# A change to a kernel

A Trainium2 kernel in raw Bass. Each change is traced through the code before it is run; then its result is given, and at the end why.

## The inputs

The reference program's inputs, by name, type and shape:

~~~text
L0_attn_hidden: float32 [4, 512, 256]
L0_attn_time_decay: float32 [256]
L0_attn_time_first: float32 [256]
L0_attn_time_mix_key: float32 [1, 1, 256]
L0_attn_time_mix_value: float32 [1, 1, 256]
L0_attn_time_mix_receptance: float32 [1, 1, 256]
L0_attn_Wk: float32 [256, 256]
L0_attn_Wv: float32 [256, 256]
L0_attn_Wr: float32 [256, 256]
L0_attn_Wo: float32 [256, 256]
L0_ffn_w_router: float32 [16, 256]
L0_ffn_w_gate: float32 [16, 256, 256]
L0_ffn_w_up: float32 [16, 256, 256]
L0_ffn_w_down: float32 [16, 256, 256]
~~~

## The kernel

This version passes the check below. Parts that the changes do not touch are left out, as marked.

~~~python
import concourse.bass as bass
from concourse import mybir
from contextlib import ExitStack
BATCH, SEQ, D = 4, 512, 256
E, TOPK = 16, 4
P = 128
C = D // P
TOK = BATCH * SEQ
T = TOK // P
TB = SEQ // P
ROWS = TOK * TOPK
UNIT = 2 * P
LEVELS = ROWS // (E * P)
NEED = LEVELS * E // 2
MORE = 3 * 16
FIRST = NEED + 2
LAG = 6
LEAVING = 2 * (NEED + LAG - FIRST)
NP = NEED + MORE // 2
BLOCKS = (NP - FIRST) // 2
PLACE = TOK + P
IDLE = LEVELS
IDLE_ROW = E * PLACE + LEVELS * P
ODD = 2 * E * PLACE
GROUPS = T // 2
LN_EPS = 1e-5
NEG_INF = -1e38
AHEAD_MAX = 34.5
assert LEVELS == 4 and NEED == 32 and C == 2 and NP % 2 == 0
def rwkv_times_moe(nc, x_in, vec_in, wkT_in, wvT_in, wrT_in, woT_in, wrouT_in, wgu_in, wd_in, out):
    f32, i32 = mybir.dt.float32, mybir.dt.int32
    f16 = mybir.dt.float16
    ALU = mybir.AluOpType
    ACT = mybir.ActivationFunctionType
    X = mybir.AxisListType.X
    places = IDLE_ROW + IDLE * P
    x_rows = nc.dram_tensor("x_rows", [places, D], f32, kind="Internal").ap()
    y_rows = nc.dram_tensor("y_rows", [places, D], f32, kind="Internal").ap()
    x_v = x_in.rearrange("b (t p) d -> p b t d", p=P)
    out_order = lambda a: a.rearrange("b (t p) d -> p (b t) d", p=P)
    out_v = out_order(out)
    y_bits = y_rows.bitcast(i32)
    ctx = ExitStack()
    with ctx:
        def sb(name, shape, dt=f32):
            return ctx.enter_context(nc.sbuf_tensor(name, shape, dt))
        def sem(name):
            return ctx.enter_context(nc.semaphore(name))
        wdn = sb("wdn", [P, C, E, D])
        wgu = sb("wgu", [P, E, C, 2 * D])
        kv = sb("kv", [P, 2, C, TOK])
        kT, vT = kv[:, 0], kv[:, 1]
        y4 = kv[:, :, :, :].rearrange("p a c n -> p (a c) n")
        rT = sb("rT", [P, C, TOK])
        woT = sb("woT", [P, C, D])
        ident = sb("ident", [P, P])
        vec = sb("vec", [P, 5 * C])
        decay = sb("decay", [P, C])
# ... lines 59 to 66 left out
        XG = 4
        XNT = C * BATCH * (SEQ + 1)
        MIXN = C * SEQ
        RINGS = 4
        arena = sb("arena", [P, XNT + 6 * MIXN + 3 * C * D + 2 * D])
        at = [0]
        def carve(n):
            at[0] += n
            return arena[:, at[0] - n:at[0]]
        xnT = carve(XNT).rearrange("p (c b s) -> p c b s", c=C, b=BATCH)
        mix = [[carve(MIXN).rearrange("p (c s) -> p c s", c=C) for _ in range(3)] for _ in range(2)]
        wT = [carve(C * D).rearrange("p (c n) -> p c n", c=C) for _ in range(3)]
        at[0] = 0
        xg_own = carve(2 * 2 * D).rearrange("p (b j n) -> p b j n", b=2, j=2)
        xTg = carve(2 * C * UNIT).rearrange("p (b c t) -> p b c t", b=2, c=C)
        sg = carve(2 * C * UNIT).rearrange("p (b n) -> p b n", b=2)
        xg_mid = carve(2 * 2 * D).rearrange("p (b j n) -> p b j n", b=2, j=2)
        hT = carve(2 * C * UNIT).rearrange("p (b h t) -> p b h t", b=2, h=C)
        ysb = carve(2 * 2 * D).rearrange("p (b j n) -> p b j n", b=2, j=2)
        mrun = carve(SEQ + 1)
        num = carve(SEQ + 1)
        den = carve(SEQ + 1)
        args = carve(3 * SEQ).rearrange("p (a s) -> p a s", a=3)
        ta = carve(SEQ)
        tb = carve(SEQ)
        xre = carve(RINGS * 2 * D).rearrange("p (q n) -> p q n", q=RINGS)
        xg = [xg_own[:, 0], xg_own[:, 1], xg_mid[:, 0], xg_mid[:, 1]]
        assert len(xg) == XG
        wrou = sb("wrou", [P, C, E])
        x_sb = wgu[:, E - LEVELS:E].rearrange("p e c n -> p (e c n)").rearrange("p (t n) -> p t n", n=D)
        LATE = RINGS * 2 * D
        late = sb("late", [P, LATE])
        acc = late[:, :].rearrange("p (q n) -> p q n", q=RINGS)
        lgT = vT[0:E, 1, :].rearrange("e (b s) -> e b s", b=BATCH)
        scr_of = [wgu[:, E - 2 * LEVELS:E - LEVELS].rearrange("p e c n -> p (e c n)")]
        scr_at, scr_end = [0], [T * D]
        def scratch(*shape):
            n = 1
            for s in shape:
                n *= s
            v = scr_of[0][:, scr_at[0]:scr_at[0] + n]
            scr_at[0] += n
            assert scr_at[0] <= scr_end[0]
            if len(shape) == 1:
                return v
            names = "abc"[:len(shape)]
            return v.rearrange(f"p ({' '.join(names)}) -> p {' '.join(names)}", **dict(zip(names, shape)))
        stats = scratch(T, 6)
        mv = scratch(T, 2)
        veps, rstd, nbias = (scratch(T) for _ in range(3))
        mhalf = scratch(TB)
        cgt = scratch(T)
        gt, eq, pre, pos, chosen_pos, lg = (scratch(T, E) for _ in range(6))
        base = [scratch(E) for _ in range(BATCH + 1)]
        ones16 = scratch(E)
        limits, below = scratch(2, E), scratch(2, E, T)
        tiles_due, due_f = scratch(2, E), scratch(2)
        totals = scratch(E)
        ntilei, ntr = (scratch(E).bitcast(i32) for _ in range(2))
        m8, k8 = (scratch(T, 8) for _ in range(2))
        before, ones = (scratch(P // 2).bitcast(f16) for _ in range(2))
        by_expert = scratch(2, E)
        spill_end, spill = (by_expert[:, n, :] for n in range(2))
        on_diag, of_expert = scratch(2, E)[0:E], scratch(2)[0:E]
        ended = scratch(2 * MORE // 2).bitcast(f16)[0:E, :].rearrange("e (q n) -> e q n", q=2)
        iota_more, row_base, skipped = (scratch(MORE) for _ in range(3))
        leaving_rows = scratch(LEAVING)
        scr_of[0], scr_at[0], scr_end[0] = late, 0, LATE
        prob, slot, keep, z = (scratch(T, E) for _ in range(4))
        sel_flat = scratch(T * E // 2).bitcast(f16)
        sel = sel_flat.rearrange("p (t e) -> p t e", t=T)
        rsum, rinv, wsum, winv = (scratch(T) for _ in range(4))
        unmix = scratch(3 * C)
        srow = scratch(TOPK)
        endi, endf = scratch(1)[0:1].bitcast(i32), scratch(1)[0:1]
        counted = scratch(3, E)[0:1]
        most, most_due, late_f = scratch(3)[0:1], scratch(3)[0:1], scratch(1)[0:1]
        late_prod, eqs = (mix[0][w].rearrange("p c (u n) -> p (c u) n", n=TOPK * E) for w in range(2))
        wsel, coef = (mix[0][2][:, 0, n * T * E:(n + 1) * T * E].rearrange("p (t n) -> p t n", t=T) for n in range(2))
        ps = ctx.enter_context(nc.psum_tensor("ps", [P, 8, 512], f32))
        B_XT, B_G, B_HT, B_Y, B_R = 0, 1, 5, 6, 7
        XT_BANK = [B_XT, B_HT]
        LAST_Y_BANK = [(B_Y, B_XT), (B_HT, B_G)]
        XN_BANK = [(B_XT, B_Y), (B_HT, B_G + 3)]
        logits = ps[:, B_R, 0:T * E].rearrange("p (t e) -> p t e", t=T)
        LG_BANK = [B_G, B_G + 1, B_XT, B_Y]
        COUNT_BANK = [B_HT, B_XT, B_Y, B_HT]
        prefix = [ps[:, COUNT_BANK[b], 0:(TB + 1) * E].rearrange("p (t e) -> p t e", t=TB + 1) for b in range(BATCH)]
        more_ps = ps[0:1, B_R, 0:2 * MORE].rearrange("p (q n) -> p q n", q=2)
        x_in_s = [sem(f"x_in{b}") for b in range(BATCH)]
        route_in, proj_in, wo_in = sem("route_in"), sem("proj_in"), sem("wo_in")
        wgu_in_s, wdn_in = [sem(f"wgu_in{i}") for i in range(2 + E // 2)], sem("wdn_in")
        more_loaded = [sem(f"more_loaded{i}") for i in range(4)]
        zeros_ready, zeros_stored, ends_known = sem("zeros_ready"), sem("zeros_stored"), sem("ends_known")
        consts = sem("consts")
        N_CONSTS = 13
        var_ready, rstd_ready, nbias_ready = sem("var_ready"), sem("rstd_ready"), sem("nbias_ready")
        lg_psum, lg_ready, lg_copied = sem("lg_psum"), sem("lg_ready"), sem("lg_copied")
        unmix_ready, shift_ready = sem("unmix_ready"), sem("shift_ready")
        xn_ready = [sem(f"xn_ready{b}") for b in range(BATCH)]
        xnt_psum, xnt_ready = sem("xnt_psum"), sem("xnt_ready")
        zcol = sem("zcol")
        mix_ready = sem("mix_ready")
        decay_ready = sem("decay_ready")
        proj_psum, proj_out = sem("proj_psum"), sem("proj_out")
        logits_ready, z_ready, ez_ready = sem("logits_ready"), sem("z_ready"), sem("ez_ready")
        sel_ready, count_ready = sem("sel_ready"), sem("count_ready")
        place_ready, due_known = sem("place_ready"), sem("due_known")
        x_out = [sem(f"x_out{i}") for i in range(4)]
        tiles_out = sem("tiles_out")
        slots_known, weights_ready = sem("slots_known"), sem("weights_ready")
        ended_ready, more_psum, more_known = sem("ended_ready"), sem("more_psum"), sem("more_known")
        pool_turn = sem("pool_turn")
        xg_in = [sem(f"xg_in{i}") for i in range(XG)]
        y_out = [sem(f"y_out{i}") for i in range(2)]
        xt_psum, xt_ready = sem("xt_psum"), sem("xt_ready")
        gate_psum, up_psum, sg_ready, h_ready = sem("gate_psum"), sem("up_psum"), sem("sg_ready"), sem("h_ready")
        y_psum, y_ready = sem("y_psum"), sem("y_ready")
        last_y_psum, last_y_ready = sem("last_y_psum"), sem("last_y_ready")
        args_ready, exps_ready = sem("args_ready"), sem("exps_ready")
        wkv_ready = sem("wkv_ready")
        dve_step, pool_step = sem("dve_step"), sem("pool_step")
        y_in = [sem(f"y_in{i}") for i in range(RINGS)]
        y_last_in = [sem(f"y_last_in{i}") for i in range(2 * TOPK)]
        xre_in = [sem(f"xre_in{i}") for i in range(RINGS)]
        out_stored = [sem(f"out_stored{i}") for i in range(RINGS)]
        acc_ready, silu_ready, s_psum, s_ready, res_ready = (
            sem("acc_ready"), sem("silu_ready"), sem("s_psum"), sem("s_ready"), sem("res_ready"))
        ffn_times_s = sem("ffn_times_s")
        AGAIN = range(GROUPS, 2 * GROUPS - 1)
        def finished(m):
            return m + (1 if m < GROUPS - 1 else 2)
        def uses(m):
            return 1 + m // RINGS
        def ring_uses(m):
            return sum(2 if i == GROUPS - 1 else 1 for i in range(m % RINGS, m + 1, RINGS))
        def tiles_of(m):
            g = m % GROUPS
            return slice(2 * g, 2 * g + 2)
        def tiles(i):
            if i < E // 2:
                return [(2 * i % (E // 2) + j, 2 * i // (E // 2)) for j in range(2)]
            if i < E:
                return [(i, j) for j in range(2)]
            return [(2 * i % E + j, 2 * i // E) for j in range(2)]
        def experts(i):
            return tuple(e for e, _ in tiles(i))
        def rows(i, j):
            e, level = tiles(i)[j]
            return e * PLACE + level * P
        def more_spaces(i):
            return 2 * (i % 4), 2 * (i % 4) + 1
        def wait(eng, s, value):
            if not isinstance(value, int) or value > 0:
                eng.wait_ge(s, value)
        def units_used(eng):
            return (eng.value_load(used[0:1, 0:1], min_val=FIRST // 2, max_val=NP // 2),
                    eng.value_load(used[0:1, 1:2], min_val=FIRST - LAG, max_val=NP - LAG))
        def again(eng):
            return eng.value_load(used[0:1, 5:6], min_val=0, max_val=1)
        def optional(eng, blocks, body):
            def level(k):
                if k < BLOCKS:
                    with eng.If(blocks > FIRST // 2 + k):
                        body(FIRST + 2 * k)
                        body(FIRST + 2 * k + 1)
                        level(k + 1)
            level(0)
        ARGS = ("max", "keep", "new", "out")
        USES = ("num", "den", "sum")
        ENDS = ("rec0", "rec1", "end")
        US = {"max": 1.3, "keep": 0.75, "new": 0.75, "out": 1.2, "num": 2.0, "den": 1.95, "sum": 1.4, "rec0": 1.75, "rec1": 1.75, "end": 1.4}
        PIECES = BATCH * C
        WKV_STEPS = 26
        WKV_AT, EXP_AT, WKV_DONE = {}, {1: 0}, {}
# ... lines 242 to 257 left out
        MORE_AT = NEED - 5
        S_AT = {WKV_DONE[2 * (n // 2) + 1] + 3 + n % 2: n for n in range(GROUPS)}
        SUMMED_AT = {26 + m: (m,) for m in range(5)}
        GATED_AT = {28 + m: (m,) for m in range(4)}
        SILU_AT = {29 + m: m for m in range(5)}
# ... lines 263 to 265 left out
        def _(sp):
            for b in range(BATCH):
                sp.dma_start(x_sb[:, b * TB:(b + 1) * TB, :], x_v[:, b]).then_inc(x_in_s[b], 16)
            sp.dma_start(woT[:, :, :], woT_in.rearrange("(c p) n -> p c n", p=P)).then_inc(wo_in, 16)
# ... lines 270 to 281 left out
            def load(i):
                wait(sp, xt_psum, i - XG + 1)
                for j in range(2):
                    sp.dma_start(xg[i % XG][:, j, :], x_rows[rows(i, j):rows(i, j) + P, :]).then_inc(xg_in[i % XG], 16)
            def store_y(i):
                sp.wait_ge(y_ready, i + 1)
                for j in range(2):
                    sp.dma_start(y_rows[rows(i, j):rows(i, j) + P, :], ysb[:, i % 2, j, :]).then_inc(y_out[i % 2], 16)
            def tile_row(n):
                return sp.value_load(more_row[0:1, n], min_val=LEVELS * P, max_val=places - P)
            def load_more(i):
                wait(sp, xt_psum, i - XG + 1)
                for j in range(2):
                    n = LEAVING + 2 * (i - NEED) + j
                    row = tile_row(slice(n, n + 1))
                    sp.dma_start(xg[i % XG][:, j, :], x_rows[bass.ds(row, P), :]).then_inc(xg_in[i % XG], 16)
            def store_more(ready, value, par, j, row):
                sp.wait_ge(ready, value)
                sp.dma_start(y_rows[bass.ds(row, P), :], ysb[:, par, j, :]).then_inc(y_out[par], 16)
            def load_x(m):
                q = m % RINGS
                if m >= RINGS:
                    sp.wait_ge(res_ready, finished(m - RINGS))
                sp.dma_start(xre[:, q].rearrange("p (t n) -> p t n", t=2), out_order(x_in)[:, tiles_of(m)]).then_inc(xre_in[q], 16)
            def store(m):
                q = m % RINGS
                sp.wait_ge(res_ready, finished(m))
                sp.dma_start(out_v[:, tiles_of(m)], acc[:, q].rearrange("p (t n) -> p t n", t=2)).then_inc(out_stored[q], 16)
            sp.wait_ge(due_known, 1)
            for level in range(2):
                tiles_due = sp.value_load(due[0:1, level:level + 1], min_val=1, max_val=T)
                sp.wait_ge(tiles_out, tiles_due)
                if level == 0:
# ... lines 315 to 317 left out
                    load(1)
                    sp.wait_ge(mix_ready, BATCH * 3)
                    load(2)
                    load(3)
# ... lines 322 to 325 left out
            for i in range(XG, NEED):
# ... lines 327 to 331 left out
                if i == E // 2:
                    sp.wait_ge(proj_out, BATCH * 3 * C)
                    for m in range(RINGS):
                        load_x(m)
# ... lines 336 to 341 left out
            def step(i):
                load_more(i)
                for j in range(2):
                    n = 2 * (i - FIRST) + j
                    store_more(y_ready, i - LAG + 1, i % 2, j, tile_row(slice(n, n + 1)))
# ... lines 347 to 376 left out
        def _(pool):
            done = [0]
            def link(ins):
                done[0] += 1
                ins.then_inc(pool_step, 1)
                pool.wait_ge(pool_step, done[0])
            link(pool.memset(ident[:, :], 0.0))
            pool.affine_select(out=ident[:, :], in_=ident[:, :], compare_op=ALU.not_equal, fill=1.0,
                               base=0, pattern=[[-1, P]], channel_multiplier=1).then_inc(consts, 1)
            pool.memset(mhalf, -0.5).then_inc(consts, 1)
# ... lines 387 to 399 left out
            pool.wait_ge(consts, N_CONSTS)
            for b in range(BATCH):
                t = slice(b * TB, (b + 1) * TB)
                pool.wait_ge(var_ready, b + 1)
# ... lines 404 to 406 left out
            def tile_stored(t):
                pool.wait_ge(x_out[t % 4], 16 * TOPK * (t // 4 + 1))
                pool.sem_inc(tiles_out, 1)
# ... lines 410 to 419 left out
            def rows_ready(units):
                for par in range(2):
                    pool.wait_ge(y_out[par], units)
            def load_slot(q, j, t, k, done):
                at_n = (2 * q + j) * D
                pool.indirect_dma_start(out=y4[:, k, at_n:at_n + D].bitcast(i32), out_offset=None, in_=y_bits,
                                        in_offset=bass.IndirectOffsetOnAxis(ap=place[:, t, TOPK - 1 - k:TOPK - k], axis=0)
                                        ).then_inc(done, 16)
            def load_rows(m):
                q = m % RINGS
                if m < RINGS:
                    pool.wait_ge(wkv_ready, C * (q + 1))
                else:
                    pool.wait_ge(acc_ready, finished(m - RINGS))
                for j in range(2):
                    for k in range(TOPK):
                        load_slot(q, j, 2 * (m % GROUPS) + j, k, y_in[q])
# ... lines 437 to 459 left out
        def _(act):
            for dst, src in ((vec[:, :], vec_in), (wrou[:, :, :], wrouT_in.rearrange("(c p) n -> p c n", p=P))):
                act.dma_start(dst, src).then_inc(route_in, 16)
            for w, src in enumerate((wkT_in, wvT_in, wrT_in)):
                act.dma_start(wT[w], src.rearrange("(c p) n -> p c n", p=P)).then_inc(proj_in, 16)
            def load_experts(i):
                act.wait_ge(more_known, 1)
                act.wait_ge(up_psum, i - E // 2 + 1 if i < NEED + 4 else i - 3)
                for a in range(2):
                    n = 2 * (i - NEED) + a
                    expert = act.value_load(more_expert[0:1, n:n + 1], min_val=0, max_val=E - 1)
                    act.dma_start(wgu[:, more_spaces(i)[a]].rearrange("p c n -> p (c n)"),
                                  wgu_in[bass.ds(expert, 1)].rearrange("a p n -> p (a n)")).then_inc(more_loaded[i % 4], 16)
            def load_expert(e):
                act.dma_start(wgu[:, e].rearrange("p c n -> p (c n)"), wgu_in[e]).then_inc(wgu_in_s[2 + e - E // 2], 16)
            def normalise(b):
                act.wait_ge(nbias_ready, b + 1)
                for t in range(b * TB, (b + 1) * TB):
                    nc.scalar.activation(x_sb[:, t, :], x_sb[:, t, :], ACT.Identity,
                                         bias=nbias[:, t:t + 1], scale=rstd[:, t:t + 1]).then_inc(xn_ready[b], 1)
            def evac_xnt(b):
                for c in range(C):
                    act.wait_ge(xnt_psum, C * b + c + 1)
                    nc.scalar.copy(xnT[:, c, b, 1:SEQ + 1], ps[:, XN_BANK[b % 2][c], :]).then_inc(xnt_ready, 1)
            def shifted(b, w):
                act.wait_ge(xnt_ready, C * (b + 1))
                if b == 0:
                    act.wait_ge(zcol, 1)
                    act.wait_ge(unmix_ready, 1)
                if b >= 2:
                    act.wait_ge(proj_psum, ((b - 2) * 3 + w + 1) * C)
                for c in range(C):
                    ins = nc.scalar.activation(mix[b % 2][w][:, c, :], xnT[:, c, b, 0:SEQ], ACT.Copy,
                                               scale=unmix[:, w * C + c:w * C + c + 1])
                ins.then_inc(shift_ready, 1)
# ... lines 495 to 507 left out
            shifted(1, 2)
            for b in range(BATCH):
                for w in range(3):
                    for c in range(C):
                        n = (b * 3 + w) * C + c
                        act.wait_ge(proj_psum, n + 1)
                        dst = (kT, vT, rT)[w][:, c, b * SEQ:(b + 1) * SEQ]
                        src = ps[:, B_G + n % 4, :]
                        if w == 2:
                            nc.scalar.activation(dst, src, ACT.Sigmoid).then_inc(proj_out, 1)
                        else:
                            nc.scalar.copy(dst, src).then_inc(proj_out, 1)
                    if b == 1 and w == 1:
                        act.wait_ge(z_ready, 1)
                        nc.scalar.activation(prob, z, ACT.Exp).then_inc(ez_ready, 1)
                    if b + 2 < BATCH:
                        shifted(b + 2, w)
            def evac_x(i):
                act.wait_ge(xt_psum, i + 1)
                wait(act, up_psum, i - 1)
                nc.scalar.copy(xTg[:, i % 2].rearrange("p c t -> p (c t)"), ps[:, XT_BANK[i % 2], :]).then_inc(xt_ready, 1)
            def silu(i, par):
                act.wait_ge(gate_psum, i + 1)
                wait(act, h_ready, i - 1)
                nc.scalar.activation(sg[:, par], ps[:, B_G + 2 * par, :], ACT.Silu).then_inc(sg_ready, 1)
            def evac_y(i, par, scattered):
                act.wait_ge(y_psum, i + 1)
                wait(act, y_out[par], scattered)
                nc.scalar.copy(ysb[:, par].rearrange("p j n -> p (j n)"), ps[:, B_Y, :]).then_inc(y_ready, 1)
            def evac_s(n):
                act.wait_ge(s_psum, n + 1)
                nc.scalar.copy(rT[:, :, 2 * n * P:2 * (n + 1) * P], ps[:, B_R, :].rearrange("p (c s) -> p c s", c=C)).then_inc(s_ready, 1)
            def silu_acc(m):
                act.wait_ge(acc_ready, finished(m))
                nc.scalar.activation(acc[:, m % RINGS, :], acc[:, m % RINGS, :], ACT.Silu).then_inc(silu_ready, 1)
# ... lines 543 to 563 left out
            def end(i):
                if i > 1:
                    evac_y(i - 2, i % 2, 32 * ((i - 2) // 2))
                if i in S_AT:
                    evac_s(S_AT[i])
            def drain(units):
                end(units - 1)
                silu(units - 1, (units - 1) % 2)
                for n in range(2):
                    par = n % 2
                    act.wait_ge(y_out[par], 32 * (units // 2 - 1))
                    for j in range(2):
                        act.wait_ge(last_y_psum, 2 * n + j + 1)
                        nc.scalar.copy(ysb[:, par, j, :], ps[:, LAST_Y_BANK[n][j], j * D:(j + 1) * D]).then_inc(last_y_ready, 1)
            def optional_from(units):
                if units == NP:
# ... lines 580 to 591 left out
            def two_more(units):
                end(units - 1)
                begin(units)
                end(units)
                begin(units + 1)
                optional_from(units + 2)
# ... lines 598 to 605 left out
                    end(i)
            optional_from(FIRST)
            for m in range(len(SILU_AT), GROUPS - 1):
                silu_acc(m)
            for n in range(4):
                act.wait_ge(more_loaded[n], loads[n // 2])
            for j in range(2):
                act.wait_ge(acc_ready, GROUPS + j)
                a = acc[:, (GROUPS - 1) % RINGS, j * D:(j + 1) * D]
                nc.scalar.activation(a, a, ACT.Silu).then_inc(silu_ready, 1)
            with act.If(once_more > 0):
                for m in AGAIN:
                    silu_acc(m)
        @block.tensor
        def _(pe):
            def product(dst, lhsT, rhs):
                for c in range(C):
                    ins = nc.tensor.matmul(dst, lhsT(c), rhs(c), start=(c == 0), stop=(c == C - 1))
                return ins
            def transpose_xn(b):
                for c in range(C):
                    wait(pe, xnt_ready, C * (b - 2) + c + 1)
                    for t in range(TB):
                        if c == 0:
                            pe.wait_ge(xn_ready[b], t + 1)
                        ins = nc.tensor.transpose(ps[:, XN_BANK[b % 2][c], t * P:(t + 1) * P],
                                                  x_sb[:, b * TB + t, c * P:(c + 1) * P], ident[:, :])
                    ins.then_inc(xnt_psum, 1)
            def route(b):
                pe.wait_ge(xnt_ready, C * (b + 1))
                product(ps[0:E, LG_BANK[b], :], lambda c: wrou[:, c, :], lambda c: xnT[:, c, b, 1:SEQ + 1]).then_inc(lg_psum, 1)
            def logits_back(b):
                pe.wait_ge(lg_ready, b + 1)
                if b > 0:
                    pe.wait_ge(lg_copied, b)
                for t in range(TB):
                    ins = nc.tensor.transpose(logits[:, b * TB + t, :], lgT[:, b, t * P:(t + 1) * P], ident[0:E, 0:E])
                ins.then_inc(logits_ready, 1)
            pe.wait_ge(consts, N_CONSTS)
            transpose_xn(0)
            transpose_xn(1)
            pe.wait_ge(route_in, 16 * 2)
            route(0)
            transpose_xn(2)
            route(1)
            logits_back(0)
            transpose_xn(3)
            route(2)
            logits_back(1)
            route(3)
            pe.wait_ge(proj_in, 16 * 3)
            def project(b, between=lambda n: None):
                for w in range(3):
                    pe.wait_ge(mix_ready, b * 3 + w + 1)
                    for c in range(C):
                        n = (b * 3 + w) * C + c
                        wait(pe, proj_out, n - 3)
                        product(ps[:, B_G + n % 4, :], lambda h: wT[w][:, h, c * P:(c + 1) * P],
                                lambda h: mix[b % 2][w][:, h, :]).then_inc(proj_psum, 1)
                        between(w * C + c)
            def count_rows(b):
                pe.wait_ge(sel_ready, b + 1)
                for u in range(TB):
                    t = b * TB + u
                    nc.tensor.matmul(prefix[b][:, u + 1:, :], ones, sel[:, t, :].unsqueeze(1).to_broadcast([P, TB - u, E]),
                                     start=(u == 0), stop=False)
                    ins = nc.tensor.matmul(prefix[b][:, u, :], before, sel[:, t, :], start=False, stop=(u == TB - 1))
                ins.then_inc(count_ready, 1)
            def between0(n):
                if n == 0:
                    logits_back(2)
                if n == 1:
                    count_rows(1)
                if n == 3:
                    logits_back(3)
                if n == 4:
                    count_rows(2)
            def between1(n):
                if n == 1:
                    count_rows(3)
            def count_ended():
                pe.wait_ge(ended_ready, 1)
                nc.tensor.matmul(more_ps, ones[0:E, 0:1], ended, start=True, stop=True).then_inc(more_psum, 1)
            count_rows(0)
            project(0, between0)
            project(1, between1)
            project(2)
            count_ended()
            project(3)
            def transpose_x(i):
                pe.wait_ge(xg_in[i % XG], 32 * (i // XG + 1))
                wait(pe, xt_ready, i - 1)
                for c in range(C):
                    for j in range(2):
                        ins = nc.tensor.transpose(ps[:, XT_BANK[i % 2], (c * 2 + j) * P:(c * 2 + j + 1) * P],
                                                  xg[i % XG][:, j, c * P:(c + 1) * P], ident[:, :])
                ins.then_inc(xt_psum, 1)
            def gate_up(i, par, spaces):
                pe.wait_ge(xt_ready, i + 1)
                pieces = [(spaces[0], 0, UNIT)] if spaces[0] == spaces[1] else [(e, a * P, P) for a, e in enumerate(spaces)]
                for half, free, done in ((0, sg_ready, gate_psum), (1, h_ready, up_psum)):
                    wait(pe, free, i - 1)
                    for e, first, n in pieces:
                        for h in range(C):
                            at_n = half * D + h * P
                            ins = product(ps[:, B_G + 2 * par + half, h * UNIT + first:h * UNIT + first + n],
                                          lambda c: wgu[:, e, c, at_n:at_n + P],
                                          lambda c: xTg[:, par, c, first:first + n])
                    ins.then_inc(done, 1)
            def down_tile(bank, j, par, w):
                return product(ps[:, bank, j * D:(j + 1) * D], lambda h: hT[:, par, h, j * P:(j + 1) * P], w)
            def held(e):
                return lambda h: wdn[:, h, e, :]
            def chosen(n):
                e = pe.value_load(more_expert[0:1, n:n + 1], min_val=0, max_val=E - 1)
                return lambda h: wdn[:, h, bass.ds(e, 1), :].rearrange("p a n -> p (a n)")
            def down(i, par, ww):
                pe.wait_ge(h_ready, i + 1)
                wait(pe, y_ready, i)
                down_tile(B_Y, 0, par, ww[0])
                down_tile(B_Y, 1, par, ww[1]).then_inc(y_psum, 1)
            def down_last(n, i, par, ww):
                pe.wait_ge(h_ready, i + 1)
                if n == 0:
                    pe.wait_ge(y_ready, i)
                for j in range(2):
                    down_tile(LAST_Y_BANK[n][j], j, par, ww[j]).then_inc(last_y_psum, 1)
            def project_out(n):
                pe.wait_ge(wkv_ready, C * (n // 2 + 1))
                wait(pe, s_ready, n)
                for j in range(2):
                    t = 2 * n + j
                    ins = product(ps[:, B_R, j * D:(j + 1) * D], lambda c: rT[:, c, t * P:(t + 1) * P],
                                  lambda c: woT[:, c, :])
                ins.then_inc(s_psum, 1)
            more_down = {}
            def down_weights(i):
                return [held(e) for e in experts(i)] if i < NEED else more_down[i]
# ... lines 744 to 756 left out
            def gate_up_more(i):
                pe.wait_ge(more_loaded[i % 4], 32 * ((i - NEED) // 4 + 1))
                gate_up(i, i % 2, more_spaces(i))
            def end(i):
                if i == 2:
                    pe.wait_ge(wdn_in, 16)
                if i > 1:
                    down(i - 2, i % 2, down_weights(i - 2))
                if i in S_AT:
                    if S_AT[i] == 0:
                        pe.wait_ge(wo_in, 16)
                    project_out(S_AT[i])
            def drain(units):
                end(units - 1)
                gate_up_more(units - 1)
                for n in range(2):
                    down_last(n, units - 2 + n, n, down_weights(units - 2 + n))
# ... lines 774 to 787 left out
            def two_more(units):
                end(units - 1)
                begin(units)
                end(units)
                begin(units + 1)
                optional_from(units + 2)
            for i in range(FIRST):
                if i == 1:
                    pe.wait_ge(proj_out, BATCH * 3 * C)
                if i == NEED - 2:
                    pe.wait_ge(more_known, 1)
# ... lines 799 to 805 left out
        def _(dve):
            V = nc.vector
            done = [0]
            def link(ins):
                done[0] += 1
                ins.then_inc(dve_step, 1)
                dve.wait_ge(dve_step, done[0])
            def inner(a, n=E):
                return a.unsqueeze(2).to_broadcast([a.shape[0], a.shape[1], n])
            V.memset(zeros[:, :], 0.0).then_inc(zeros_ready, 1)
            V.memset(xnT[:, :, :, 0:1], 0.0).then_inc(zcol, 1)
            def statistics(first, n):
                for t in range(first, first + n):
                    ins = V.bn_stats(stats[:, t, :], x_sb[:, t, :])
                return ins
            def variances(b):
                for t in range(b * TB, (b + 1) * TB):
                    ins = V.bn_aggr(mv[:, t, :], stats[:, t, :])
                ins.then_inc(var_ready, 1)
            def mean_bias(b):
                t = slice(b * TB, (b + 1) * TB)
                dve.wait_ge(rstd_ready, b + 1)
                dve.wait_ge(var_ready, b + 1)
                V.scalar_tensor_tensor(out=nbias[:, t], in0=mv[:, t, 0], scalar=-1.0, in1=rstd[:, t],
                                       op0=ALU.mult, op1=ALU.mult).then_inc(nbias_ready, 1)
# ... lines 831 to 833 left out
            dve.wait_ge(x_in_s[1], 16)
            statistics(TB, TB // 2)
            mean_bias(0)
            link(statistics(TB + TB // 2, TB // 2))
            variances(1)
            dve.wait_ge(route_in, 16 * 2)
            V.tensor_scalar(unmix, vec[:, 2 * C:5 * C], -1.0, 1.0, ALU.mult, ALU.add).then_inc(unmix_ready, 1)
            dve.wait_ge(x_in_s[2], 16)
            statistics(2 * TB, TB // 2)
            mean_bias(1)
            link(statistics(2 * TB + TB // 2, TB // 2))
            variances(2)
            dve.wait_ge(x_in_s[3], 16)
            link(statistics(3 * TB, TB))
            variances(3)
            for b in (2, 3):
                dve.wait_ge(var_ready, b + 1)
                dve.wait_ge(rstd_ready, b + 1)
                for t in range(b * TB, (b + 1) * TB):
                    ins = V.tensor_scalar(x_sb[:, t, :], x_sb[:, t, :], mv[:, t, 0:1], rstd[:, t:t + 1],
                                          ALU.subtract, ALU.mult)
                ins.then_inc(xn_ready[b], TB)
            def mixed(b, w):
                dve.wait_ge(shift_ready, b * 3 + w + 1)
                for c in range(C):
                    ins = V.scalar_tensor_tensor(out=mix[b % 2][w][:, c, :], in0=xnT[:, c, b, 1:SEQ + 1],
                                                 scalar=vec[:, (2 + w) * C + c:(2 + w) * C + c + 1],
                                                 in1=mix[b % 2][w][:, c, :], op0=ALU.mult, op1=ALU.add)
                ins.then_inc(mix_ready, 1)
            flat = lambda a: a.rearrange("p a b -> p (a b)")
            def evac_logits(b):
                dve.wait_ge(lg_psum, b + 1)
                V.tensor_copy(lgT[:, b, :], ps[0:E, LG_BANK[b], :]).then_inc(lg_ready, 1)
            def choose(b):
                tt = slice(b * TB, (b + 1) * TB)
                dve.wait_ge(logits_ready, b + 1)
                V.tensor_copy(lg[:, tt], logits[:, tt]).then_inc(lg_copied, 1)
                dve.wait_ge(lg_copied, b + 1)
                for t in range(b * TB, (b + 1) * TB):
                    ins = V.max(m8[:, t, :], lg[:, t, :])
                link(ins)
                kth = m8[:, tt, TOPK - 1]
                V.tensor_tensor(gt[:, tt], lg[:, tt], inner(kth), ALU.is_gt)
                link(V.tensor_tensor(eq[:, tt], lg[:, tt], inner(kth), ALU.is_equal))
                V.tensor_reduce(cgt[:, tt], gt[:, tt], X, ALU.add)
                link(V.tensor_tensor_scan(flat(pre[:, tt]), flat(keep[:, tt]), flat(eq[:, tt]), 0.0, ALU.mult, ALU.add))
                link(V.tensor_tensor(pre[:, tt], pre[:, tt], inner(cgt[:, tt]), ALU.add))
                link(V.scalar_tensor_tensor(out=eq[:, tt], in0=pre[:, tt], scalar=float(TOPK), in1=eq[:, tt],
                                            op0=ALU.is_le, op1=ALU.mult))
                V.tensor_tensor(sel[:, tt], gt[:, tt], eq[:, tt], ALU.add).then_inc(sel_ready, 1)
            dve.wait_ge(consts, N_CONSTS)
            dve.wait_ge(decay_ready, 1)
            V.tensor_scalar(decay[:, :], decay[:, :], -1.0, None, ALU.mult)
            over = lambda a, n=TB: a.unsqueeze(1).to_broadcast([P, n, E])
            def places_of(b):
                tt = slice(b * TB, (b + 1) * TB)
                dve.wait_ge(count_ready, b + 1)
                V.tensor_tensor(pos[:, tt], prefix[b][:, 0:TB, :], over(base[b]), ALU.add)
                link(V.tensor_tensor(base[b + 1], prefix[b][:, TB, :], base[b], ALU.add))
                link(V.tensor_tensor(chosen_pos[:, tt], pos[:, tt], sel[:, tt], ALU.mult))
                for t in range(b * TB, (b + 1) * TB):
                    ins = V.max(k8[:, t, :], chosen_pos[:, t, :])
                link(ins)
                V.tensor_scalar(place[:, tt, :], k8[:, tt, 0:TOPK], -1.0, None, ALU.add).then_inc(place_ready, 1)
            def levels_due():
                V.tensor_scalar(row_end[:, :], base[BATCH][0:1], -1.0, None, ALU.add).then_inc(ends_known, 1)
                for level in range(2):
                    ins = V.tensor_tensor(below[0:1, level], pos[0:1].rearrange("p t e -> p e t"),
                                          limits[0:1, level].unsqueeze(2).to_broadcast([1, E, T]), ALU.is_lt)
                link(ins)
                link(V.tensor_reduce(tiles_due[0:1], below[0:1], X, ALU.add))
                link(V.tensor_reduce(due_f[0:1], tiles_due[0:1], X, ALU.max))
                V.tensor_copy(due[:, :], due_f[0:1]).then_inc(due_known, 1)
            evac_logits(0)
            mixed(0, 0)
            evac_logits(1)
            choose(0)
            mixed(0, 1)
            places_of(0)
            evac_logits(2)
            choose(1)
            mixed(0, 2)
            places_of(1)
            evac_logits(3)
            choose(2)
            mixed(1, 0)
            places_of(2)
            choose(3)
            dve.wait_ge(sel_ready, BATCH)
            V.tensor_tensor(z, lg, inner(m8[:, :, 0]), ALU.subtract).then_inc(z_ready, 1)
            mixed(1, 1)
            places_of(3)
            levels_due()
            mixed(1, 2)
            eq4 = eqs.rearrange("p t (s e) -> p t s e", s=TOPK)
            by_slot = lambda a: a.unsqueeze(2).to_broadcast([P, T, TOPK, E])
            def row_weights():
                dve.wait_ge(ez_ready, 1)
                dve.wait_ge(proj_psum, (BATCH - 1) * 3 * C)
                V.tensor_reduce(rsum, prob, X, ALU.add)
                link(V.tensor_tensor_scan(flat(slot), flat(keep), flat(sel), 0.0, ALU.mult, ALU.add))
                V.tensor_tensor(slot, slot, sel, ALU.mult)
                link(V.reciprocal(rinv, rsum))
                V.tensor_tensor(eq4, by_slot(slot), srow.unsqueeze(1).unsqueeze(3).to_broadcast([P, T, TOPK, E]), ALU.is_equal)
                link(V.tensor_tensor(prob, prob, inner(rinv), ALU.mult))
                link(V.tensor_tensor(wsel, prob, sel, ALU.mult))
                link(V.tensor_reduce(wsum, wsel, X, ALU.add))
                link(V.reciprocal(winv, wsum))
                link(V.tensor_tensor(coef, wsel, inner(winv), ALU.mult))
                late4 = late_prod.rearrange("p t (s e) -> p t s e", s=TOPK)
                link(V.tensor_tensor(late4, eq4, by_slot(coef), ALU.mult))
                V.tensor_reduce(coef4[:, :, :], late4, X, ALU.add).then_inc(weights_ready, 1)
            def ended_before():
                link(V.tensor_tensor(totals, base[BATCH], base[0], ALU.subtract))
                link(V.tensor_scalar(ntilei, totals, float(P - 1), None, ALU.add))
                link(V.tensor_scalar(ntr, ntilei, ODD - P, None, ALU.bitwise_and))
                link(V.tensor_scalar(spill, ntr, float(-LEVELS * P), 0.0, ALU.add, ALU.max))
                link(V.tensor_tensor_scan(spill_end, ones16, spill, 0.0, ALU.mult, ALU.add))
                link(V.tensor_tensor(on_diag, by_expert[0:E], ident[0:E, 0:E].unsqueeze(1).to_broadcast([E, 2, E]), ALU.mult))
                link(V.tensor_reduce(of_expert, on_diag, X, ALU.add))
                link(V.tensor_scalar(ended[:, 0], iota_more[0:E], of_expert[:, 0:1], None, ALU.is_ge))
                V.tensor_scalar(ended[:, 1], ended[:, 0], of_expert[:, 1:2], None, ALU.mult).then_inc(ended_ready, 1)
            def due_in_time():
                link(V.tensor_tensor(counted, pos[0:1, 6:T:4, :], base[0][0:1].unsqueeze(1).to_broadcast([1, 3, E]), ALU.subtract))
                link(V.tensor_reduce(most, counted, X, ALU.max))
                link(V.tensor_tensor(most, most, most_due[0:1], ALU.is_gt))
                link(V.tensor_reduce(late_f, most, X, ALU.max))
                V.tensor_copy(used[:, 5:6], late_f)
            def more_tiles():
                dve.wait_ge(more_psum, 1)
                V.tensor_scalar(more_expert[:, :], more_ps[:, 0, :], float(E - 1), None, ALU.min)
                V.tensor_copy(more_row[:, 0:LEAVING], leaving_rows[0:1])
                link(V.tensor_tensor(skipped[0:1], row_base[0:1], more_ps[:, 1, :], ALU.subtract))
                V.scalar_tensor_tensor(out=more_row[:, LEAVING:], in0=more_ps[:, 0, :], scalar=float(PLACE), in1=skipped[0:1],
                                       op0=ALU.mult, op1=ALU.add).then_inc(more_known, 1)
            def slots_done():
                half, a, b, c = used[:, 0:1], used[:, 9:10], used[:, 10:11], endi
                link(V.tensor_scalar(endf, spill_end[0:1, E - 1:E], 1.0 / P, float(2 * NEED + 3), ALU.mult, ALU.add))
                link(V.tensor_scalar(endi, endf, float(2 * FIRST), None, ALU.max))
                link(V.tensor_scalar(half, endi, 2, None, ALU.logical_shift_right))
                V.tensor_scalar(used[:, 1:2], half, 2, -LAG, ALU.mult, ALU.add)
                V.tensor_scalar(used[:, 3:4], half, 32, None, ALU.mult)
                V.tensor_scalar(used[:, 6:7], half, 4, -2 * FIRST, ALU.mult, ALU.add)
                link(V.tensor_scalar(a, half, -(NEED // 2 - 1), None, ALU.add))
                link(V.tensor_scalar(b, a, 1, None, ALU.logical_shift_right))
                link(V.tensor_scalar(c, half, -(NEED // 2 - 2), None, ALU.add))
                link(V.tensor_scalar(c, c, 1, None, ALU.logical_shift_right))
                V.tensor_scalar(used[:, 11:12], c, (NP - NEED) // 4, 32, ALU.min, ALU.mult)
                V.tensor_scalar(used[:, 7:8], b, 32, None, ALU.mult).then_inc(slots_known, 1)
            mixed(2, 0)
            ended_before()
            mixed(2, 1)
            due_in_time()
            mixed(2, 2)
            slots_done()
            mixed(3, 0)
            mixed(3, 1)
            mixed(3, 2)
            row_weights()
            def hidden(i, par):
                dve.wait_ge(sg_ready, i + 1)
                dve.wait_ge(up_psum, i + 1)
                wait(dve, y_psum, i - 1)
                V.tensor_tensor(hT[:, par].rearrange("p h t -> p (h t)"), sg[:, par], ps[:, B_G + 2 * par + 1, :],
                                ALU.mult).then_inc(h_ready, 1)
            def wkv(o, c, part):
                piece = o * C + c
                cols = slice(o * SEQ, (o + 1) * SEQ)
                k, v, r = kT[:, c, cols], vT[:, c, cols], rT[:, c, cols]
                w, first = decay[:, c:c + 1], vec[:, C + c:C + c + 1]
                m_old, m_new = mrun[:, 0:SEQ], mrun[:, 1:SEQ + 1]
                e_keep, e_new, e_out = (args[:, a, :] for a in range(3))
                H = SEQ // 2
                if part == "max":
                    V.memset(mrun[:, 0:1], NEG_INF)
                    link(V.tensor_tensor_scan(m_new, w.to_broadcast([P, SEQ]), k, NEG_INF, ALU.add, ALU.max))
                elif part == "keep":
                    V.scalar_tensor_tensor(out=e_keep, in0=m_old, scalar=w, in1=m_new, op0=ALU.add, op1=ALU.subtract)
                elif part == "new":
                    V.memset(e_out[:, 0:1], 0.0)
                    V.tensor_tensor(e_new, k, m_new, ALU.subtract)
                elif part == "out":
                    link(V.scalar_tensor_tensor(out=e_out[:, 1:SEQ], in0=k[:, 1:SEQ], scalar=first, in1=m_old[:, 1:SEQ], op0=ALU.add,
                                                op1=ALU.subtract))
                    V.tensor_scalar(e_out, e_out, AHEAD_MAX, None, ALU.min).then_inc(args_ready, 1)
                elif part == "num":
# ... lines 1020 to 1022 left out
                    link(V.tensor_tensor(tb, e_new, v, ALU.mult))
                    link(V.tensor_tensor_scan(num[:, 1:SEQ + 1], e_keep, tb, 0.0, ALU.mult, ALU.add))
                elif part == "den":
                    V.tensor_tensor_scan(den[:, 1:SEQ + 1], e_keep, e_new, 0.0, ALU.mult, ALU.add)
                    link(V.tensor_tensor(ta, e_out, v, ALU.mult))
                elif part == "sum":
                    V.tensor_tensor(ta, ta, num[:, 0:SEQ], ALU.add)
                    link(V.tensor_tensor(tb, e_out, den[:, 0:SEQ], ALU.add))
                elif part == "rec0":
                    V.reciprocal(tb[:, 0:H], tb[:, 0:H])
                elif part == "rec1":
                    link(V.reciprocal(tb[:, H:SEQ], tb[:, H:SEQ]))
                elif part == "end":
                    link(V.tensor_tensor(ta, ta, tb, ALU.mult))
# ... lines 1037 to 1054 left out
            def gated(m):
                q, g = m % RINGS, m % GROUPS
                dve.wait_ge(silu_ready, finished(m))
                dve.wait_ge(s_ready, g + 1)
                a = acc[:, q].rearrange("p (c n) -> p c n", c=C)
                link(V.tensor_tensor(a, a, rT[:, :, 2 * g * P:2 * (g + 1) * P], ALU.mult))
                dve.wait_ge(xre_in[q], 16 * uses(m))
                V.tensor_tensor(acc[:, q], acc[:, q], xre[:, q], ALU.add).then_inc(res_ready, 1)
            more_tiles()
            dve.wait_ge(proj_out, BATCH * 3 * C)
            for part in ARGS:
                wkv(0, 0, part)
# ... lines 1067 to 1076 left out
            once_more = again(dve)
            optional(dve, blocks, lambda i: hidden(i - 2, i % 2))
            hidden(low + LAG - 2, FIRST % 2)
            gated(4)
# ... lines 1081 to 1102 left out
            def last_gated(j):
                dve.wait_ge(silu_ready, last + j + 1)
                dve.wait_ge(s_ready, GROUPS)
                a = acc[:, q, j * D:(j + 1) * D]
                link(V.tensor_tensor(a, a, rT[:, j, 2 * last * P:2 * (last + 1) * P], ALU.mult))
                dve.wait_ge(xre_in[q], 16 * uses(last))
                V.tensor_tensor(a, a, xre[:, q, j * D:(j + 1) * D], ALU.add).then_inc(res_ready, 1)
# ... lines 1110 to 1118 left out
def kernel(**inputs):
# ... lines 1120 to 1136 left out
    args = [nc.dram_tensor(k, v.shape, mybir.dt.from_np(v.dtype), kind="ExternalInput").ap() for k, v in arrays.items()]
    out = nc.dram_tensor("out", arrays["x_in"].shape, mybir.dt.float32, kind="ExternalOutput").ap()
# ... lines 1139 to 1142 left out
~~~

## The check

Each version is built for the chip and then run in the instruction-level simulator with its race detector on. The run must end, and the outputs must be finite and agree with the reference within bounds. A version can fail by a data race, a semaphore race, a deadlock, NaN or inf, wrong values, a read of memory that it has not written, or a refusal by the build. The simulator fills memory that was never written with NaN and refuses most reads of bytes that still belong to an earlier tile. The race detector takes semaphore waits and drains, with what follows from them, as order. Queue order serves between TensorE's matmuls and transposes, except in the row-tile case below; on another engine it does not order a compute instruction's write after an earlier compute instruction's read, whatever the distance. It also counts as data races, when nothing orders them, two engines on one PSUM bank and 32-partition quadrant, reads included; two matmuls from different row tiles of one tiling mode into one bank and quadrant; and two Pool instructions in which different Q7 cores both read or both write the same 16 partitions, the cores being counted from each operand's start partition. A wait on an engine's compute instruction covers its earlier compute instructions. Most reads of SBUF or PSUM bytes last written under another tensor's name are refused, padding included.

## Change 1, to the kernel above

~~~diff
--- before.py
+++ after.py
@@ -97,7 +97,6 @@
         LATE = RINGS * 2 * D
         late = sb("late", [P, LATE])
         acc = late[:, :].rearrange("p (q n) -> p q n", q=RINGS)
-        lgT = vT[0:E, 1, :].rearrange("e (b s) -> e b s", b=BATCH)
         scr_of = [wgu[:, E - 2 * LEVELS:E - LEVELS].rearrange("p e c n -> p (e c n)")]
         scr_at, scr_end = [0], [T * D]
         def scratch(*shape):
@@ -148,9 +147,9 @@
         XT_BANK = [B_XT, B_HT]
         LAST_Y_BANK = [(B_Y, B_XT), (B_HT, B_G)]
         XN_BANK = [(B_XT, B_Y), (B_HT, B_G + 3)]
-        logits = ps[:, B_R, 0:T * E].rearrange("p (t e) -> p t e", t=T)
-        LG_BANK = [B_G, B_G + 1, B_XT, B_Y]
-        COUNT_BANK = [B_HT, B_XT, B_Y, B_HT]
+        LG_BANK = [B_R, B_G + 2, B_XT, B_Y]
+        logits = [ps[:, LG_BANK[b], 0:TB * E].rearrange("p (t e) -> p t e", t=TB) for b in range(BATCH)]
+        COUNT_BANK = [B_HT, B_R, B_HT, B_R]
         prefix = [ps[:, COUNT_BANK[b], 0:(TB + 1) * E].rearrange("p (t e) -> p t e", t=TB + 1) for b in range(BATCH)]
         more_ps = ps[0:1, B_R, 0:2 * MORE].rearrange("p (q n) -> p q n", q=2)
         x_in_s = [sem(f"x_in{b}") for b in range(BATCH)]
@@ -161,7 +160,7 @@
         consts = sem("consts")
         N_CONSTS = 13
         var_ready, rstd_ready, nbias_ready = sem("var_ready"), sem("rstd_ready"), sem("nbias_ready")
-        lg_psum, lg_ready, lg_copied = sem("lg_psum"), sem("lg_ready"), sem("lg_copied")
+        logits_ready, lg_copied = sem("logits_ready"), sem("lg_copied")
         unmix_ready, shift_ready = sem("unmix_ready"), sem("shift_ready")
         xn_ready = [sem(f"xn_ready{b}") for b in range(BATCH)]
         xnt_psum, xnt_ready = sem("xnt_psum"), sem("xnt_ready")
@@ -169,7 +168,7 @@
         mix_ready = sem("mix_ready")
         decay_ready = sem("decay_ready")
         proj_psum, proj_out = sem("proj_psum"), sem("proj_out")
-        logits_ready, z_ready, ez_ready = sem("logits_ready"), sem("z_ready"), sem("ez_ready")
+        z_ready, ez_ready = sem("z_ready"), sem("ez_ready")
         sel_ready, count_ready = sem("sel_ready"), sem("count_ready")
         place_ready, due_known = sem("place_ready"), sem("due_known")
         x_out = [sem(f"x_out{i}") for i in range(4)]
@@ -633,13 +632,8 @@
                     ins.then_inc(xnt_psum, 1)
             def route(b):
                 pe.wait_ge(xnt_ready, C * (b + 1))
-                product(ps[0:E, LG_BANK[b], :], lambda c: wrou[:, c, :], lambda c: xnT[:, c, b, 1:SEQ + 1]).then_inc(lg_psum, 1)
-            def logits_back(b):
-                pe.wait_ge(lg_ready, b + 1)
-                if b > 0:
-                    pe.wait_ge(lg_copied, b)
                 for t in range(TB):
-                    ins = nc.tensor.transpose(logits[:, b * TB + t, :], lgT[:, b, t * P:(t + 1) * P], ident[0:E, 0:E])
+                    ins = product(logits[b][:, t, :], lambda c: xnT[:, c, b, 1 + t * P:1 + (t + 1) * P], lambda c: wrou[:, c, :])
                 ins.then_inc(logits_ready, 1)
             pe.wait_ge(consts, N_CONSTS)
             transpose_xn(0)
@@ -648,10 +642,8 @@
             route(0)
             transpose_xn(2)
             route(1)
-            logits_back(0)
             transpose_xn(3)
             route(2)
-            logits_back(1)
             route(3)
             pe.wait_ge(proj_in, 16 * 3)
             def project(b, between=lambda n: None):
@@ -673,20 +665,19 @@
                 ins.then_inc(count_ready, 1)
             def between0(n):
                 if n == 0:
-                    logits_back(2)
+                    count_rows(0)
                 if n == 1:
+                    pe.wait_ge(lg_copied, 2)
+                if n == 2:
                     count_rows(1)
-                if n == 3:
-                    logits_back(3)
-                if n == 4:
+                if n == 5:
                     count_rows(2)
             def between1(n):
-                if n == 1:
+                if n == 3:
                     count_rows(3)
             def count_ended():
                 pe.wait_ge(ended_ready, 1)
                 nc.tensor.matmul(more_ps, ones[0:E, 0:1], ended, start=True, stop=True).then_inc(more_psum, 1)
-            count_rows(0)
             project(0, between0)
             project(1, between1)
             project(2)
@@ -861,13 +852,11 @@
                                                  in1=mix[b % 2][w][:, c, :], op0=ALU.mult, op1=ALU.add)
                 ins.then_inc(mix_ready, 1)
             flat = lambda a: a.rearrange("p a b -> p (a b)")
-            def evac_logits(b):
-                dve.wait_ge(lg_psum, b + 1)
-                V.tensor_copy(lgT[:, b, :], ps[0:E, LG_BANK[b], :]).then_inc(lg_ready, 1)
+            def copy_logits(b):
+                dve.wait_ge(logits_ready, b + 1)
+                V.tensor_copy(lg[:, b * TB:(b + 1) * TB], logits[b]).then_inc(lg_copied, 1)
             def choose(b):
                 tt = slice(b * TB, (b + 1) * TB)
-                dve.wait_ge(logits_ready, b + 1)
-                V.tensor_copy(lg[:, tt], logits[:, tt]).then_inc(lg_copied, 1)
                 dve.wait_ge(lg_copied, b + 1)
                 for t in range(b * TB, (b + 1) * TB):
                     ins = V.max(m8[:, t, :], lg[:, t, :])
@@ -904,27 +893,28 @@
                 link(V.tensor_reduce(tiles_due[0:1], below[0:1], X, ALU.add))
                 link(V.tensor_reduce(due_f[0:1], tiles_due[0:1], X, ALU.max))
                 V.tensor_copy(due[:, :], due_f[0:1]).then_inc(due_known, 1)
-            evac_logits(0)
             mixed(0, 0)
-            evac_logits(1)
+            copy_logits(0)
             choose(0)
+            copy_logits(1)
             mixed(0, 1)
+            copy_logits(2)
             places_of(0)
-            evac_logits(2)
+            copy_logits(3)
             choose(1)
             mixed(0, 2)
             places_of(1)
-            evac_logits(3)
+            mixed(1, 0)
             choose(2)
-            mixed(1, 0)
+            mixed(1, 1)
             places_of(2)
+            mixed(1, 2)
             choose(3)
             dve.wait_ge(sel_ready, BATCH)
             V.tensor_tensor(z, lg, inner(m8[:, :, 0]), ALU.subtract).then_inc(z_ready, 1)
-            mixed(1, 1)
+            mixed(2, 0)
             places_of(3)
             levels_due()
-            mixed(1, 2)
             eq4 = eqs.rearrange("p t (s e) -> p t s e", s=TOPK)
             by_slot = lambda a: a.unsqueeze(2).to_broadcast([P, T, TOPK, E])
             def row_weights():
@@ -980,7 +970,6 @@
                 link(V.tensor_scalar(c, c, 1, None, ALU.logical_shift_right))
                 V.tensor_scalar(used[:, 11:12], c, (NP - NEED) // 4, 32, ALU.min, ALU.mult)
                 V.tensor_scalar(used[:, 7:8], b, 32, None, ALU.mult).then_inc(slots_known, 1)
-            mixed(2, 0)
             ended_before()
             mixed(2, 1)
             due_in_time()
~~~

### Trace

1. The diff, in order.
   - `lgT`, a view of `vT`, goes.
   - `LG_BANK` becomes [7, 3, 0, 6], with one `logits[b]` view of 64 columns per batch.
   - `COUNT_BANK` becomes [5, 7, 5, 7].
   - Semaphores `lg_psum` and `lg_ready` go. `logits_ready` and `lg_copied` stay.
   - `route(b)` now makes [128, 16] products per token tile. `logits_back` goes.
   - `count_rows(0..3)` move to after local pieces 0, 2, 5 of project(0) and 3 of project(1). A PE wait on `lg_copied` 2 is added after piece 1.
   - DVE: `evac_logits` is replaced by `copy_logits`, and `mixed`, `choose` and `places_of` are reordered, with `mixed(2, 0)` ahead of `places_of(3)`.

2. Shapes of the new product. `xnT[:, c, b, 1 + t * P:1 + (t + 1) * P]` is [128, 128] as lhsT and `wrou[:, c, :]` is [128, 16] as rhs. The Trainium skill's tensor-engine page gives lhsT.T @ rhs, so the output is [128 tokens, 16 experts], which fits `logits[b][:, t, :]`. For t=3 the columns are 385..512 of 513, inside the row and past the zero column. `evac_xnt` wrote columns 1..512, and `wait_ge(xnt_ready, C * (b + 1))` covers both c. `wrou` is covered by `route_in` 32. Contraction runs over the same D, so the values match the old transposed form up to rounding.

3. Does `start` for t=1 damage t=0? Each product is start at c=0 and stop at c=1, and each finishes before the next t opens. The Trainium skill's PSUM page says the first matmul clears bits over the bank but not data. Columns 0..15 keep their finished sums. This closes.

4. Banks at route time. XN_BANK is (0, 6) for even batches and (5, 4) for odd.
   - route(0) writes bank 7 and route(1) bank 3, neither an XN bank.
   - route(2) writes bank 0, which ACT reads for batch 2. PE waits `xnt_ready` 6, that is, both batch 2 evacuations.
   - route(3) writes bank 6, also batch 2's, after `xnt_ready` 8.
   
   Nothing collides.

5. Projection uses banks 1 + n % 4, so n=0..3 give 1, 2, 3, 4. Is logits[1] in bank 3 overwritten or read at once with n=2? `between0(1)` runs after n=1 and holds PE at `pe.wait_ge(lg_copied, 2)`, met by `copy_logits(1)`. Piece n=2 is issued after it. Bank 4 at n=3 had batch 3's transpose, whose evacuation route(3) awaited. ACT reads bank 3 only after `proj_psum` 3. Closed.

6. Counting banks.
   - count_rows(0), bank 5: batch 3's c=0 was evacuated before route(3).
   - count_rows(1), bank 7: logits[0] was read by `copy_logits(0)`, covered by `lg_copied` 2.
   - count_rows(2), bank 5 again: prefix[0] is read in `places_of(0)`. PE waits `sel_ready` 3, from the end of `choose(2)`, later on DVE, and a wait on a compute instruction covers the engine's earlier compute instructions.
   - count_rows(3), bank 7: prefix[1] is read in `places_of(1)`, before `choose(2)`, so `sel_ready` 4 covers it.
   - `more_ps`, bank 7: `ended_ready` follows `places_of(3)`.
   
   While PE writes each, DVE does `mixed` (SBUF only) or waits `count_ready`. In bank 7 the u=0 start clears old bits, so column group 0 is overwritten, as wanted.

7. logits[2] and logits[3], banks 0 and 6, are next written by the FFN transposes and down products. PE has by then passed `mix_ready` 12, and `copy_logits(3)` is far earlier on DVE. Closed.

8. Deadlock, first trips. DVE: `mixed(0,0)` (shift_ready 1), `copy_logits(0)`, `choose(0)` gives sel_ready 1, `copy_logits(1)` gives lg_copied 2. PE: n=0 on mix_ready 1, count_rows(0) on sel_ready 1, n=1, then lg_copied 2. DVE: `mixed(0,1)`, `copy_logits(2)`, `places_of(0)` on count_ready 1, `copy_logits(3)`, `choose(1)` gives sel_ready 2. PE: n=2 on mix_ready 2, count_rows(1). DVE: `mixed(0,2)`, `places_of(1)` on count_ready 2. route(2) and route(3) precede projection on PE, so the copies do not wait for it.

9. Middle and last trips. PE n=3; n=4 needs mix_ready 3 and proj_out 1; n=5; count_rows(2) needs sel_ready 3. DVE reaches `choose(2)` after `mixed(1,0)` on shift_ready 4, and `shifted(1, 2)` ends before ACT's projection loop, so 6 shifts come free of PE waits. `places_of(2)` gets count_ready 3. PE n=6..9 need mix_ready 4 and 5, given by `mixed(1,0)` and `mixed(1,1)`. count_rows(3) after n=9 needs sel_ready 4, after `mixed(1,2)` and `choose(3)`. No cycle.

10. Can ACT's `z_ready` wait close a cycle? It stands after pieces 8 and 9. DVE signals z after `choose(3)`, which needs count_ready 3 but not 4. `mixed(2,0)` needs shift_ready 7, from `shifted(2,0)` after piece 1, before that wait. `places_of(3)` then gets count_ready 4. project(2) piece 12 needs mix_ready 7, present. It closes.

11. Same-engine hazards on DVE. `choose(b)` waits `lg_copied` b+1 before `V.max`; the copies increment from one engine in order. `lg` slices are disjoint. z reads all of `lg` after sel_ready 4. `places_of(b)` reads `sel` behind count_ready, which followed sel_ready. `mixed(2,0)` writes `mix[0][0]` only after `shifted(2,0)` waited `proj_psum` 2, so PE's reads are done. `ended_before`, now next to `levels_due`, reads `base[BATCH]`, linked in `places_of(3)`; its scratch outputs are separate.

12. Waits removed with their blocks. `lg_psum` and `lg_ready` have no remaining printed user. `lgT` no longer borrows `vT`, so ACT's copies there lose a hazard. The order of `mixed` calls is unchanged, so `mix_ready` values keep their meaning.

13. Arena reuse. xg[0] covers columns 0..511 of xnT and xg[1] 512..1023, batches 0 and 1. Loads come after `due_known`, now later than `mixed(1,2)`, and DVE had waited `logits_ready` for all routes. load(2) also waits mix_ready 12. The lines around load(0) are left out, but these orders hold without them.

14. Weighing: no fault is found. The riskiest new access is the n=2 projection into bank 3 over logits[1]; `pe.wait_ge(lg_copied, 2)` closes it. Next is the reuse of banks 5 and 7, closed by `sel_ready`. The remaining doubt lies in left-out lines that might rely on the old order. The forecast is a pass.

Verdict before the run: it passes the check (chance of passing: 88 in 100).

### Result

The version passed the check. It also gave the right result on a Trainium2 chip.

## Why change 1 passed

A near version failed with a data race:

~~~text
PsumBankConflict: PSUM bank conflict (core 0): DVE READ(ps) and the earlier PE WRITE(ps) both use PSUM bank 3, partitions 0-31, and nothing orders them: the earlier instruction is PE instruction #78 and engine DVE is only synchronized with PE instructions through #74.
Prior Instruction I-4624 :  PE Matmult out=[dt.float32@ps_set+1536:[[4096, 128], [1, 512]]] in=[dt.float32@arena_set+5640:[[12296, 128], [1, 512]], dt.float32@arena_set+11016:[[12296, 128], [1, 128]]] start_tensor_calc=False stop_tensor_calc=True tile_size=(128, 128) tile_position=(0, 0)  update:S[proj_psum]++1
[cut]
~~~

From that version to this one:

~~~diff
--- before.py
+++ after.py
@@ -667,4 +667,6 @@
                 if n == 0:
                     count_rows(0)
+                if n == 1:
+                    pe.wait_ge(lg_copied, 2)
                 if n == 2:
                     count_rows(1)
@@ -851,8 +853,9 @@
                 ins.then_inc(mix_ready, 1)
             flat = lambda a: a.rearrange("p a b -> p (a b)")
+            def copy_logits(b):
+                dve.wait_ge(logits_ready, b + 1)
+                V.tensor_copy(lg[:, b * TB:(b + 1) * TB], logits[b]).then_inc(lg_copied, 1)
             def choose(b):
                 tt = slice(b * TB, (b + 1) * TB)
-                dve.wait_ge(logits_ready, b + 1)
-                V.tensor_copy(lg[:, tt], logits[b]).then_inc(lg_copied, 1)
                 dve.wait_ge(lg_copied, b + 1)
                 for t in range(b * TB, (b + 1) * TB):
@@ -892,7 +895,11 @@
                 V.tensor_copy(due[:, :], due_f[0:1]).then_inc(due_known, 1)
             mixed(0, 0)
+            copy_logits(0)
             choose(0)
+            copy_logits(1)
             mixed(0, 1)
+            copy_logits(2)
             places_of(0)
+            copy_logits(3)
             choose(1)
             mixed(0, 2)
~~~

The easiest place to break is PSUM bank 3. It holds `logits[1]` and is also the bank of projection piece n=2, because `B_G + n % 4` gives 3. DVE must finish its copy before that piece is written.

In the near version the copy sat inside `choose(1)`, after `mixed(0, 1)`. Piece n=2 needs `mix_ready` 2, which `mixed(0, 1)` gives, so PE could write bank 3 before the read. The message names this pair: a DVE read and a PE write with operands at arena 5640 and 11016. Those are the h=1 halves of `mix[0][1]` and `wT[1]`, so piece n=2.

This version issues `copy_logits(1)` before `mixed(0, 1)` and adds `pe.wait_ge(lg_copied, 2)` after piece 1. By the check's rule that a wait on an engine's compute instruction covers its earlier compute instructions, `mix_ready` 2 now also covers the copy. Either line therefore orders the pair as printed. Which of them would suffice alone was not run.

The deciding rule, that two engines on one bank and quadrant need an order, comes from the check and the message. The Trainium skill's PSUM page agrees that this collision is a real hardware error. Of the counting banks, `sel_ready` 3 and 4 follow the reads of `prefix[0]` and `prefix[1]` before count_rows(2) and count_rows(3) reuse banks 5 and 7, and `lg_copied` 2 covers the read of `logits[0]` before count_rows(1) writes bank 7.

The trace in hindsight. Step 5 decided it: it found the bank 3 pair and an ordering wait. It did not mention that `mix_ready` 2 orders the same pair.

Step 6 is false where it says "DVE does `mixed` (SBUF only) or waits `count_ready`". During count_rows(0), DVE may run `copy_logits(1)` and `copy_logits(2)`, reading banks 3 and 0; the count writes bank 5, so no conflict follows. During count_rows(3), DVE may also compute `z`, which touches SBUF only.

Step 9 is too broad in "6 shifts come free of PE waits". They need `xnt_ready`, fed through `xnt_psum` by PE; only the `proj_psum` wait is absent for b below 2. PE's transposes come before its projections, so the conclusion stands. Its ACT order also rested on left-out lines, as step 13 did for load(0). The pass settles those doubts for this build.

To carry over. When matmul results move into a PSUM bank that a later product reuses, find the reader's place in its engine's order and check that some wait before the overwriting product is met only after that read.
